# A change to a kernel

A Trainium2 kernel in raw Bass. Each change is traced through the code before it is run; then its result is given, and at the end why.

## The inputs

From the reference program:

~~~python
kernel_name = 'mk_adj_resnorm_d4_adj_r2_406b77'
~~~

The reference program's inputs, by name, type and shape:

~~~text
x: float32 [128, 128, 256]
adj: float32 [128, 128, 128]
nodemask: bool [128, 128]
L0_gnn_W_qkv: float32 [256, 1536]
L0_gnn_W_out: float32 [512, 256]
L0_gnn_b_out: float32 [256]
L1_gnn_W: float32 [256, 512]
L2_gnn_Wv: float32 [256, 256]
L2_gnn_bv: float32 [256]
L2_gnn_aw: float32 [512, 1]
L2_gnn_ab: float32 [1]
L2_gnn_Wk: float32 [3, 256, 256]
L2_gnn_bk: float32 [3, 256]
L3_gnn_W: float32 [256, 256]
L3_gnn_a: float32 [512, 1]
~~~

## The kernel

This version passes the check below. Parts that the changes do not touch are left out, as marked.

~~~python
from contextlib import ExitStack
import concourse.bass as bass
from concourse import mybir
F32 = mybir.dt.float32
BF16 = mybir.dt.bfloat16
F16 = mybir.dt.float16
U8 = mybir.dt.uint8
ALU = mybir.AluOpType
ACT = mybir.ActivationFunctionType
AX = mybir.AxisListType
B = 128
N = 128
D = 256
KT = D // 128
# ... lines 15 to 26 left out
def wait(eng, sem, count):
    if not isinstance(count, int) or count > 0:
        eng.wait_ge(sem, count)
class Chain:
# ... lines 31 to 39 left out
    def settle(self, count):
        self.eng.wait_ge(self.sem, count)
    def link(self, ins):
        self.settle(self.mark(ins))
# ... lines 44 to 52 left out
def program(nc, x, adj, adj_t, nodemask, w_qkv, w_out, b_out, w1_t, wv, bv, aw, ab, wk, bk, w3, a3, out):
    with ExitStack() as top:
        x_res = top.enter_context(nc.sbuf_tensor("x_res", [N, B, D], F32))
        ident = top.enter_context(nc.sbuf_tensor("ident", [128, 128], F32))
# ... lines 57 to 63 left out
def tools(nc, tag):
    ctx = ExitStack()
    def sb(name, shape, dt=F32):
        return ctx.enter_context(nc.sbuf_tensor(f"{tag}_{name}", shape, dt))
    def bank(name):
        return ctx.enter_context(nc.psum_tensor(f"{tag}_ps_{name}", [128, BANK], F32))
    return ctx, sb, bank
def layer0(nc, x_res, ident, consts, x, adj, nodemask, w_qkv, w_out, b_out):
# ... lines 72 to 74 left out
    ctx, sb, bank = tools(nc, "a")
    with ctx:
        w_raw = x_res[:, B - KT * 3 * INNER // D:B, :].rearrange("p g d -> p (g d)").rearrange("p (k c) -> p k c", k=KT)
# ... lines 78 to 93 left out
        xT_hi = sb("xT_hi", [128, KT, 2 * N], F16)
        xT_lo = sb("xT_lo", [128, KT, 2 * N], F16)
# ... lines 96 to 117 left out
        ps_score = [bank(f"score{i}") for i in range(2)]
        ps_probT, ps_ctx = bank("probT"), bank("ctx")
        ps_out = [bank(f"out{i}") for i in range(2)]
        ps_proj = [bank(f"proj{i}") for i in range(2)]
        sem = lambda name: ctx.enter_context(nc.semaphore(f"a_{name}"))
# ... lines 123 to 138 left out
        def there(t, r):
            return not isinstance(t, int) or 2 * t + r < GROUPS
        def copied(eng, m, chunk):
            who, k = COPY[chunk]
            wait(eng, projA if who == "A" else projD, PER[who] * m + k)
        block = nc.Block()
        with block:
            @block.sync
            def _(sp):
                cols = w_qkv.rearrange("(k p) (h i d) -> p k i h d", p=128, i=3, d=DH)
                for k in range(KT):
# ... lines 150 to 154 left out
                def load(t):
                    for p in range(2):
                        m = 2 * t + p
                        wait(sp, xb_done, m - 1)
                        wait(sp, proj_done, 7 * (m - 2) + 1)
                        sp.dma_start(x_in[p][:], x[bass.ds(2 * m, 2)].rearrange("g n d -> n g d")).then_inc(x_loaded[p], 16)
                        wait(sp, gate_done, m - 1)
# ... lines 162 to 165 left out
            def _(pool):
# ... lines 167 to 173 left out
                def add_bias(t, r):
# ... lines 175 to 178 left out
                    wait(pool, res_done, 2 * m - 2)
                    nc.gpsimd.tensor_tensor(xb[p][:], x_in[p][:], b_bc[:].unsqueeze(1).to_broadcast([N, 2, D]), ALU.add).then_inc(xb_done, 1)
                def prepare(t, r):
# ... lines 182 to 184 left out
                    wait(pool, attn, 4 * (m - 1))
                    steps_of_gate = [(e_adj[:], adj_in[p][:], ALU.add), (gate[p][:], mrow[:], ALU.mult)]
                    if isinstance(m, int) and m == 0:
                        pool.wait_ge(tables, 1)
                    for table, op in ((row_lambda, ALU.mult), (row_uniform, ALU.add)):
                        steps_of_gate.append((gate[p][:], table[:, bass.ds(2 * m, 2)].unsqueeze(2).to_broadcast([N, 2, N]), op))
                    for i, (in0, in1, op) in enumerate(steps_of_gate):
                        last = nc.gpsimd.tensor_tensor(gate[p][:], in0, in1, op)
# ... lines 193 to 195 left out
                def rstd_of(g, p):
                    wait(pool, var_done, g + 1)
                    nc.gpsimd.tensor_tensor(rstd[p][:], veps[p][:], minus_half[:], ALU.pow).then_inc(rstd_done, 1)
                def spread(t, r):
                    pool.wait_ge(x_most_done, 2 * t + r + 1)
                    nc.gpsimd.tensor_tensor(x_least[:], x_most[:], headroom[:], ALU.mult)
# ... lines 202 to 224 left out
            def _(act):
                def copy_chunk(t, r, chunk):
# ... lines 227 to 229 left out
                    if chunk == X:
                        act.wait_ge(scale_done, m + 1)
                        nc.scalar.mul(xT_hi[:].rearrange("p k n -> p (k n)"), src[:], x_inv[:]).then_inc(projA, 1)
                        return
                    if chunk == KB:
                        pairs = src[:].rearrange("p (c g n) -> p c g n", c=2, g=2)
                        nc.scalar.mul(kT[p][0:64, 2:4, :, 0, :], pairs[0:64], back[p][0:64, :])
                        nc.scalar.mul(kT[p][64:128, 2:4, :, 1, :], pairs[64:128], back[p][64:128, :]).then_inc(projA, 1)
# ... lines 238 to 243 left out
                    nc.scalar.mul(dst, src[:], back[p][:]).then_inc(projA, 1)
                def exp_adj(t, r):
                    m, p, k = group(t, r)
                    act.wait_ge(adj_loaded[p], 32 * (k + 1))
                    wait(act, gate_done, m)
                    nc.scalar.copy(mrow[:], mrow_in[p][:])
                    nc.scalar.activation(e_adj[:], adj_in[p][:], ACT.Exp, scale=-1.0).then_inc(e_done, 1)
                def exp_scores(u, p):
                    act.wait_ge(max_done, u + 1)
                    for h in range(UH):
                        last = nc.scalar.activation(prob[p][:, h, :], ps_score[p][:, h * N:(h + 1) * N], ACT.Exp,
                                                    bias=negmax[p][:, h:h + 1], scale=SCALE, accum_out=rowsum[p][:, h:h + 1])
# ... lines 256 to 281 left out
            def _(dve):
# ... lines 283 to 285 left out
                setup.link(nc.vector.tensor_scalar(neg_bf[:], mask_f[:], -1.0, BIG, ALU.add, ALU.mult))
# ... lines 287 to 291 left out
                nc.vector.tensor_scalar(row_lambda[:], ps_out[0][:, 0:B], LAMBDA, None, ALU.mult)
                nc.vector.tensor_scalar(row_uniform[:], ps_out[0][:, 0:B], -LAMBDA / N, LAMBDA / N, ALU.mult, ALU.add).then_inc(tables, 1)
# ... lines 294 to 302 left out
                def scale_of(t, r):
# ... lines 304 to 307 left out
                    nc.vector.tensor_scalar(back[p][:], x_scale[:], w.scale[:], None, ALU.mult).then_inc(scale_done, 1)
                def copy_x_lo(t, r):
# ... lines 310 to 312 left out
                    nc.vector.scalar_tensor_tensor(out=xT_lo[:].rearrange(flat), in0=ps_proj[(r + X) % 2][:], scalar=x_inv[:],
                                                   in1=xT_hi[:].rearrange(flat), op0=ALU.mult, op1=ALU.subtract).then_inc(projD, 1)
                def copy_ka(t, r):
# ... lines 316 to 318 left out
                    nc.vector.tensor_scalar(kT[p][0:64, 0:2, :, 0, :], src[0:64], back[p][0:64, :], None, ALU.mult)
                    nc.vector.tensor_scalar(kT[p][64:128, 0:2, :, 1, :], src[64:128], back[p][64:128, :], None, ALU.mult).then_inc(projD, 1)
# ... lines 321 to 323 left out
                def negated(u, p, found):
                    chain.settle(found)
                    nc.vector.tensor_scalar(negmax[p][:], top4[:], -SCALE, None, ALU.mult).then_inc(max_done, 1)
                def inverse(u, p):
                    dve.wait_ge(exp_done, u + 1)
                    return chain.mark(nc.vector.reciprocal(rinv[:], rowsum[p][:]))
                def factor(g, found):
                    chain.settle(found)
                    return chain.mark(nc.vector.tensor_scalar(rinv[:], rinv[:], row_lambda[:, bass.ds(g, 1)], None, ALU.mult))
                def weigh(p, gp, gg, found):
                    chain.settle(found)
                    for h in range(UH):
                        last = nc.vector.scalar_tensor_tensor(out=prob[p][:, h, :], in0=prob[p][:, h, :], scalar=rinv[:, h:h + 1],
                                                              in1=gate[gp][:, gg, :], op0=ALU.mult, op1=ALU.add)
                    last.then_inc(attn, 1)
                def residual(g, p, gg):
                    dve.wait_ge(out_done, g + 1)
                    nc.vector.tensor_tensor(y[gg][:], ps_out[gg][:, 0:D], xb[p][:, gg, :], ALU.add).then_inc(res_done, 1)
# ... lines 342 to 345 left out
                    nc.vector.tensor_scalar(veps[gg][:], mv[gg][:, 1:2], LN_EPS, None, ALU.add).then_inc(var_done, 1)
                def norm(g, gg):
                    dve.wait_ge(rstd_done, g + 1)
                    nc.vector.tensor_scalar(x_res[:, bass.ds(g, 1), :].rearrange("p a d -> p (a d)"), y[gg][:], mv[gg][:, 0:1], rstd[gg][:],
                                            ALU.subtract, ALU.mult).then_inc(ln_done, 1)
# ... lines 351 to 357 left out
                found = factor(0, inverse(0, 0))
# ... lines 359 to 365 left out
                def body(t):
                    chain.begin(t)
                    chain.at = chain.at + prologue
                    for r in range(2):
                        n = 2 * t + r
                        for u in range(4):
# ... lines 372 to 375 left out
                            if more:
                                found = inverse(unit + 1, (u + 1) % 2)
# ... lines 378 to 417 left out
            def _(pe):
# ... lines 419 to 421 left out
                def chunk(t, r, c):
                    m, p, k = group(t, r)
                    dst = ps_proj[(r + c) % 2]
                    if c < 2:
                        who, kth = COPY[c + 5]
                        wait(pe, projA if who == "A" else projD, PER[who] * (m - 1) + kth)
                    else:
                        copied(pe, m, c - 2)
                    if c == X:
                        pe.wait_ge(x_loaded[p], 16 * (k + 1))
                        for kt in range(KT):
                            for g in range(2):
                                last = nc.tensor.transpose(dst[:, (2 * kt + g) * N:(2 * kt + g + 1) * N],
                                                           x_in[p][:, g, kt * 128:(kt + 1) * 128], ident[:])
                    elif c in (V0, V1):
                        last = split_product(nc, dst[:], [[v[:, kt, (c - V0) * N:(c - V0 + 1) * N] for kt in range(KT)] for v in (xT_hi, xT_lo)],
                                             [[v[:, kt, 2 * INNER:3 * INNER] for kt in range(KT)] for v in (w.hi, w.lo)])
                    else:
# ... lines 440 to 442 left out
                        for i in range(2):
                            columns = slice(first + i * 128, first + (i + 1) * 128)
                            last = split_product(nc, dst[:, i * 2 * N:(i + 1) * 2 * N],
                                                 [[v[:, kt, columns] for kt in range(KT)] for v in (w.hi, w.lo)],
                                                 [[v[:, kt, :] for kt in range(KT)] for v in (xT_hi, xT_lo)])
                    last.then_inc(proj_done, 1)
                def score(t, r, u):
# ... lines 450 to 454 left out
                    wait(pe, exp_done, 4 * m + u - 1)
# ... lines 456 to 463 left out
                def turn(unit, u):
                    pe.wait_ge(attn, unit + 1)
                    wait(pe, turned_sb, unit)
# ... lines 467 to 476 left out
                def body(t):
                    for r in range(2):
                        n = 2 * t + r
                        for u in range(4):
# ... lines 481 to 491 left out
                            wait(pe, ctx_lo, unit)
                            wait(pe, ctx_hi, unit)
# ... lines 494 to 506 left out
                            if u % 2 == 0:
                                wait(pe, res_done, 2 * n + gg - 1)
# ... lines 509 to 515 left out
class Norm:
    def __init__(self, nc, sb, sem, consts):
# ... lines 518 to 524 left out
        self.shift = [sb(f"shift{p}", [N, 1]) for p in range(4)]
        self.y_done, self.var_done, self.rstd_done, self.ln_done = map(sem, "y_done var_done rstd_done ln_done".split())
    MARKS = 2
    def halves(self, dve, chain, g, r):
        dve.wait_ge(self.y_done, g + 1)
        return chain.mark(self.nc.vector.bn_stats(self.stats[r][:], self.y[r][:]))
    def whole(self, chain, r):
        return chain.mark(self.nc.vector.bn_aggr(self.mv[r][:], self.stats[r][:]))
    def variance(self, chain, r, found):
        chain.settle(found)
        self.nc.vector.tensor_scalar(self.veps[r][:], self.mv[r][:, 1:2], LN_EPS, None, ALU.add).then_inc(self.var_done, 1)
    def root(self, pool, g, r):
# ... lines 537 to 539 left out
        self.nc.gpsimd.tensor_tensor(self.shift[r][:], self.mv[r][:, 0:1], self.rstd[r][:], ALU.mult)
        pool.drain()
        self.nc.gpsimd.tensor_tensor(self.shift[r][:], self.shift[r][:], self.minus_one[:], ALU.mult).then_inc(self.rstd_done, 1)
    def result(self, act, dst, g, r):
        act.wait_ge(self.rstd_done, g + 1)
        self.nc.scalar.activation(dst, self.y[r][:], ACT.Identity, bias=self.shift[r][:], scale=self.rstd[r][:]).then_inc(self.ln_done, 1)
class Split:
    def __init__(self, sb, tag, columns, groups, raw=None):
        self.raw = sb(f"{tag}_raw", [128, KT, columns]) if raw is None else raw
        self.hi = sb(f"{tag}_hi", [128, KT, columns], F16)
        self.lo = sb(f"{tag}_lo", [128, KT, columns], F16)
# ... lines 551 to 553 left out
        self.scale = sb(f"{tag}_scale", [128, n])
        self.inverse = sb(f"{tag}_inverse", [128, n])
# ... lines 556 to 559 left out
    def spread(self, nc):
        return nc.gpsimd.partition_all_reduce(self.scale[:], self.most[:], 128, bass.bass_isa.ReduceOp.max)
    def divide(self, nc, link):
        link(nc.vector.tensor_scalar(self.scale[:], self.scale[:], HEADROOM, TINY, ALU.mult, ALU.max))
        link(nc.vector.reciprocal(self.inverse[:], self.scale[:]))
        for i, (a, b) in enumerate(self.groups):
            link(nc.vector.tensor_scalar(self.hi[:, :, a:b], self.raw[:, :, a:b], self.inverse[:, i:i + 1], None, ALU.mult))
            link(nc.vector.scalar_tensor_tensor(out=self.lo[:, :, a:b], in0=self.raw[:, :, a:b], scalar=self.inverse[:, i:i + 1],
                                                in1=self.hi[:, :, a:b], op0=ALU.mult, op1=ALU.subtract))
def split_product(nc, dst, left, right):
    passes = [(kt, a, b) for kt in range(KT) for a, b in ((0, 0), (0, 1), (1, 0))]
    for i, (kt, a, b) in enumerate(passes):
        last = nc.tensor.matmul(dst, left[a][kt], right[b][kt], start=i == 0, stop=i == len(passes) - 1)
    return last
def graph_of(x_res, g):
    return x_res[:, bass.ds(g, 1), :].rearrange("p a d -> p (a d)")
class Feed:
    def __init__(self, nc, sb, sem, bank, ident, x_res, adj_t):
# ... lines 578 to 580 left out
        self.hi = [sb(f"xT_hi{p}", [128, KT, 2 * N], F16) for p in range(2)]
        self.lo = [sb(f"xT_lo{p}", [128, KT, 2 * N], F16) for p in range(2)]
        self.ps = bank("x")
        self.turned, self.hi_done, self.lo_done = map(sem, "x_turned x_hi x_lo".split())
        self.x_loaded = [sem(f"x_loaded{p}") for p in range(2)]
        self.adj_loaded = [sem(f"adj_loaded{p}") for p in range(2)]
    def load(self, sp, adj_used, per_group, after=None):
        def body(t):
            for p in range(2):
                m = 2 * t + p
                wait(sp, self.turned, m - 1)
                sp.dma_start(self.x_in[p][:], self.x_res[:, bass.ds(2 * m, 2), :]).then_inc(self.x_loaded[p], 16)
                wait(sp, adj_used, per_group * (m - 1))
# ... lines 594 to 597 left out
    def transpose(self, pe, t, q):
        m, p, k = 2 * t + q, q % 2, t + q // 2
        pe.wait_ge(self.x_loaded[p], 16 * (k + 1))
        wait(pe, self.lo_done, m)
        for kt in range(KT):
            for g in range(2):
                last = self.nc.tensor.transpose(self.ps[:, (2 * kt + g) * N:(2 * kt + g + 1) * N],
                                                self.x_in[p][:, g, kt * 128:(kt + 1) * 128], self.ident[:])
        last.then_inc(self.turned, 1)
    def copy_hi(self, act, t, q):
        act.wait_ge(self.turned, 2 * t + q + 1)
        self.nc.scalar.copy(self.hi[q % 2][:].rearrange("p k n -> p (k n)"), self.ps[:]).then_inc(self.hi_done, 1)
    def copy_lo(self, dve, t, q):
        dve.wait_ge(self.hi_done, 2 * t + q + 1)
        flat = "p k n -> p (k n)"
        self.nc.vector.tensor_tensor(self.lo[q % 2][:].rearrange(flat), self.ps[:], self.hi[q % 2][:].rearrange(flat),
                                     ALU.subtract).then_inc(self.lo_done, 1)
    def graph(self, q, p):
        return [[w[q][:, kt, p * N:(p + 1) * N] for kt in range(KT)] for w in (self.hi, self.lo)]
def there(g):
    return not isinstance(g, int) or 0 <= g < B
def layer1(nc, x_res, ident, consts, adj_t, w1_t):
    DEG_EPS = 1e-6
    ctx, sb, bank = tools(nc, "b")
    with ctx:
        sem = lambda name: ctx.enter_context(nc.semaphore(f"b_{name}"))
# ... lines 624 to 628 left out
        ps_proj = [bank(f"proj{i}") for i in range(2)]
        ps_agg = [bank(f"agg{i}") for i in range(2)]
        w_loaded, w_most, w_spread, set_up, w_ready, proj_done, proj_sb, agg_done, z_done, dve_chain = map(
            sem, "w_loaded w_most w_spread set_up w_ready proj_done proj_sb agg_done z_done dve_chain".split())
        feed = Feed(nc, sb, sem, bank, ident, x_res, adj_t)
        ln = Norm(nc, sb, sem, consts)
        with nc.Block() as block:
            @block.sync
            def _(sp):
                halves = w1_t.rearrange("(h k p) o -> p k h o", h=2, p=128)
                for h in range(2):
                    sp.dma_start(w.raw[:, :, (1 - h) * D:(2 - h) * D], halves[:, :, h, :]).then_inc(w_loaded, 16)
                feed.load(sp, agg_done, 2)
            @block.gpsimd
            def _(pool):
                pool.wait_ge(w_most, 1)
                w.spread(nc).then_inc(w_spread, 1)
                def body(t):
                    for r in range(4):
                        g = 4 * t + r
                        if there(g - 1):
                            ln.root(pool, g - 1, (r - 1) % 4)
                steps(pool, B // 4, body)
                ln.root(pool, B - 1, 3)
            @block.scalar
            def _(act):
                feed.copy_hi(act, 0, 0)
                def body(t):
                    for r in range(4):
# ... lines 658 to 661 left out
                        wait(act, z_done, g - 1)
                        nc.scalar.mul(xw[r % 2][:, :, 0:D], ps_proj[r % 2][:].rearrange("p (h d) -> p h d", h=2), w.scale[:]).then_inc(proj_sb, 1)
                        if r % 2 == 0 and there(g + 2):
                            feed.copy_hi(act, t, r // 2 + 1)
                        if there(g - 3):
                            ln.result(act, graph_of(x_res, g - 3), g - 3, (r - 3) % 4)
                steps(act, B // 4, body)
                for r in range(1, 4):
                    ln.result(act, x_res[:, B - 4 + r, :], B - 4 + r, r)
                act.wait_ge(ln.ln_done, B)
            @block.vector
            def _(dve):
                dve.wait_ge(w_loaded, 32)
                w.magnitudes(nc).then_inc(w_most, 1)
                setup = Chain(dve, set_up)
                for p in range(2):
                    setup.link(nc.vector.memset(xw[p][:, :, D:D + 1], 1.0))
                dve.wait_ge(w_spread, 1)
                w.divide(nc, setup.link)
                nc.vector.memset(deg[:], 0.0).then_inc(w_ready, 1)
                feed.copy_lo(dve, 0, 0)
                feed.copy_lo(dve, 0, 1)
                chain = Chain(dve, dve_chain, per=4 * (2 + ln.MARKS), missing=ln.MARKS)
                def body(t):
                    chain.begin(t)
# ... lines 687 to 692 stand in the diff
                            halves = ln.halves(dve, chain, g - 1, last)
                        chain.settle(floor)
                        inverse = chain.mark(nc.vector.reciprocal(rdeg[:], deg[:]))
                        if stats:
                            chain.settle(halves)
                        chain.settle(inverse)
                        nc.vector.scalar_tensor_tensor(out=z[:], in0=ps_agg[p][:, 0:D], scalar=rdeg[:], in1=xw[p][:, 1, 0:D],
                                                       op0=ALU.mult, op1=ALU.add).then_inc(z_done, 1)
                        if stats:
                            whole = ln.whole(chain, last)
                        wait(dve, ln.ln_done, g - 3)
                        dve.wait_ge(z_done, g + 1)
                        nc.vector.scalar_tensor_tensor(out=ln.y[r][:], in0=z[:], scalar=0.0, in1=graph_of(x_res, g),
# ... lines 706 to 713 stand in the diff
                chain.begin(B // 4)
                chain.settle(ln.halves(dve, chain, B - 1, 3))
                nc.vector.memset(deg[:], 0.0)
                ln.variance(chain, 3, ln.whole(chain, 3))
            @block.tensor
            def _(pe):
                def aggregate(t, r):
                    g, p, q = 4 * t + r, r % 2, r // 2 % 2
                    pe.wait_ge(proj_sb, g + 1)
                    wait(pe, z_done, g - 1)
                    if p == 0:
                        pe.wait_ge(feed.adj_loaded[q], 16 * (t + 1))
                    nc.tensor.matmul(ps_agg[p][:, 0:D + 1], feed.adj_in[q][:, p, :], xw[p][:, 0, :], start=True, stop=True).then_inc(agg_done, 1)
                feed.transpose(pe, 0, 0)
                pe.wait_ge(w_ready, 1)
                def body(t):
                    for r in range(4):
                        g, p, q = 4 * t + r, r % 2, r // 2
                        if p == 0:
                            pe.wait_ge(feed.lo_done, 2 * t + q + 1)
                        wait(pe, proj_sb, g - 1)
                        split_product(nc, ps_proj[p][:], feed.graph(q, p), [[v[:, kt, :] for kt in range(KT)] for v in (w.hi, w.lo)]).then_inc(proj_done, 1)
                        if p == 0 and there(g + 2):
                            feed.transpose(pe, t, q + 1)
# ... lines 738 to 741 left out
def layer2(nc, x_res, ident, consts, adj_t, wv, bv, aw, ab, wk, bk):
# ... lines 743 to 745 left out
    ctx, sb, bank = tools(nc, "c")
    with ctx:
        sem = lambda name: ctx.enter_context(nc.semaphore(f"c_{name}"))
        S0 = K * D
        wa = Split(sb, "wa", D + 2, [(0, D), (D, D + 2)])
        wb = Split(sb, "wb", 2 * D, [(0, 2 * D)])
        wv_sb = sb("wv", [128, KT, D])
# ... lines 753 to 757 left out
        shift = sb("shift", [128, 2])
# ... lines 759 to 761 left out
        s_col = [sb(f"s_col{p}", [N, 2]) for p in range(2)]
        logit = sb("logit", [N, N])
# ... lines 764 to 770 left out
        ps_s, ps_ay, ps_az = bank("s"), bank("ay"), bank("az")
        ps_a = [bank(f"a{i}") for i in range(2)]
        ps_b = [bank(f"b{i}") for i in range(2)]
        w_loaded, w_most, w_spread, set_up, w_ready, dve_chain = map(sem, "w_loaded w_most w_spread set_up w_ready dve_chain".split())
        a_done, b_done, y2_sb, y01_sb, y0_biased, s_done, s_turned, logit_done, leaky_done, e_done, alpha_done = map(
            sem, "a_done b_done y2_sb y01_sb y0_biased s_done s_turned logit_done leaky_done e_done alpha_done".split())
        ay_done, z_done, az_done, h_done = map(sem, "ay_done z_done az_done h_done".split())
        feed = Feed(nc, sb, sem, bank, ident, x_res, adj_t)
        ln = Norm(nc, sb, sem, consts)
        WEIGHTS = 8 * 16
        with nc.Block() as block:
            @block.sync
            def _(sp):
                wk_v = wk.rearrange("c (k p) o -> c p k o", p=128)
                sp.dma_start(wa.raw[:, :, 0:D], wk_v[2]).then_inc(w_loaded, 16)
# ... lines 786 to 792 left out
                feed.load(sp, alpha_done, 2)
            @block.gpsimd
            def _(pool):
                pool.wait_ge(w_most, 1)
                wa.spread(nc)
                wb.spread(nc).then_inc(w_spread, 1)
                pool.wait_ge(w_ready, 1)
                def body(t):
                    for r in range(4):
                        g = 4 * t + r
                        pool.wait_ge(y01_sb, g + 1)
                        nc.gpsimd.tensor_tensor(y01[r][:, 0, :], y01[r][:, 0, :], b_sum[:], ALU.add).then_inc(y0_biased, 1)
                        if there(g - 4):
                            ln.root(pool, g - 4, r)
                steps(pool, B // 4, body)
                for r in range(4):
                    ln.root(pool, B - 4 + r, r)
            @block.scalar
            def _(act):
                feed.copy_hi(act, 0, 0)
                act.wait_ge(w_ready, 1)
                def body(t):
                    for r in range(4):
                        g = 4 * t + r
                        act.wait_ge(s_done, g + 1)
                        wait(act, ay_done, g - 1)
                        nc.scalar.mul(y2[r % 2][:, 0:D], ps_a[r % 2][:, 0:D], wa.scale[:, 0:1]).then_inc(y2_sb, 1)
                        act.wait_ge(b_done, g + 1)
                        wait(act, h_done, g - 3)
                        nc.scalar.mul(y01[r][:].rearrange("p c d -> p (c d)"), ps_b[r % 2][:], wb.scale[:]).then_inc(y01_sb, 1)
                        if r % 2 == 0 and there(g + 2):
                            feed.copy_hi(act, t, r // 2 + 1)
                        if there(g - 5):
                            ln.result(act, graph_of(x_res, g - 5), g - 5, (r - 5) % 4)
                        act.wait_ge(leaky_done, g + 1)
                        wait(act, alpha_done, g - 1)
                        nc.scalar.activation(e_leaky[r % 2][:], leaky[:], ACT.Exp).then_inc(e_done, 1)
                steps(act, B // 4, body, lead=2)
                for g in range(B - 5, B):
                    ln.result(act, x_res[:, g, :], g, g % 4)
                act.wait_ge(ln.ln_done, B)
            @block.vector
            def _(dve):
                dve.wait_ge(w_loaded, WEIGHTS)
                setup = Chain(dve, set_up)
                for c in range(2):
                    for k in range(KT):
                        setup.link(nc.vector.tensor_tensor(prod[:], wv_sb[:, k, :], aw_bc[:, c, :], ALU.mult))
                        setup.link(nc.vector.reduce_sum(wa.raw[:, k, D + c:D + c + 1], prod[:], AX.X))
                wa.magnitudes(nc)
                wb.magnitudes(nc).then_inc(w_most, 1)
                setup.link(nc.vector.tensor_tensor(prod[:], aw_bc[:, 0, :], aw_bc[:, 1, :], ALU.add))
                setup.link(nc.vector.tensor_tensor(prod[:], prod[:], bv_bc[:], ALU.mult))
                setup.link(nc.vector.reduce_sum(shift[:, 0:1], prod[:], AX.X))
                setup.link(nc.vector.tensor_tensor(shift[:, 0:1], shift[:, 0:1], ab_bc[:], ALU.add))
                setup.link(nc.vector.memset(shift[:, 1:2], 0.0))
                setup.link(nc.vector.tensor_tensor(b_sum[:], bk_bc[:, 0, :], bk_bc[:, 1, :], ALU.add))
                setup.link(nc.vector.tensor_tensor(b_sum[:], b_sum[:], bk_bc[:, 2, :], ALU.add))
                for p in range(2):
                    setup.link(nc.vector.memset(y2[p][:, D:D + 1], 1.0))
                dve.wait_ge(w_spread, 1)
                wa.divide(nc, setup.link)
                wb.divide(nc, setup.link)
                nc.vector.memset(row[:], 0.0).then_inc(w_ready, 1)
                feed.copy_lo(dve, 0, 0)
                chain = Chain(dve, dve_chain, per=4 * (2 + ln.MARKS), missing=2 * 2 + 4 * ln.MARKS)
                def body(t):
                    chain.begin(t)
                    for r in range(4):
                        slot(t, r)
                    if not (isinstance(t, int) and t > 0):
                        chain.end(t)
# ... lines 865 to 874 stand in the diff
                            dve.wait_ge(feed.adj_loaded[r1 // 2], 16 * ((t if r else t - 1) + 1))
                        nc.vector.tensor_tensor(alpha[r1][:], e_leaky[1 - p][:], feed.adj_in[r1 // 2][:, 1 - p, :], ALU.mult).then_inc(alpha_done, 1)
                    if there(g - 2):
                        dve.wait_ge(ay_done, g - 1)
                        floor = chain.mark(nc.vector.tensor_scalar(row[:], ps_ay[:, D:D + 1], SUM_EPS, None, ALU.add))
                    if there(g - 3):
                        dve.wait_ge(az_done, g - 2)
                        dve.wait_ge(y0_biased, g - 2)
                        nc.vector.scalar_tensor_tensor(out=h[:], in0=ps_az[:, 0:D], scalar=rrow[r3][:], in1=y01[r3][:, 0, :],
                                                       op0=ALU.mult, op1=ALU.add).then_inc(h_done, 1)
# ... lines 885 to 890 stand in the diff
                        chain.settle(inverse)
                        nc.vector.scalar_tensor_tensor(out=z[p][:], in0=ps_ay[:, 0:D], scalar=rrow[r2][:], in1=y01[r2][:, 1, :],
                                                       op0=ALU.mult, op1=ALU.add).then_inc(z_done, 1)
                    if new:
                        dve.wait_ge(s_turned, g + 1)
                        nc.vector.tensor_scalar(logit[:], ps_s[:, 0:N], s_col[p][:, 0:1], None, ALU.add).then_inc(logit_done, 1)
                    if there(g - 3):
                        if there(g - 4):
                            chain.settle(halves)
                        wait(dve, ln.ln_done, g - 6)
                        dve.wait_ge(h_done, g - 2)
                        nc.vector.scalar_tensor_tensor(out=ln.y[r3][:], in0=h[:], scalar=0.0, in1=graph_of(x_res, g - 3),
                                                       op0=ALU.max, op1=ALU.add).then_inc(ln.y_done, 1)
                    elif there(g - 4):
                        chain.settle(halves)
                        nc.vector.memset(row[:], 0.0)
                    if there(g - 4):
                        whole = ln.whole(chain, r4)
                    if new:
                        dve.wait_ge(logit_done, g + 1)
                        nc.vector.scalar_tensor_tensor(out=leaky[:], in0=logit[:], scalar=SLOPE, in1=logit[:],
                                                       op0=ALU.mult, op1=ALU.max).then_inc(leaky_done, 1)
                    if there(g - 4):
                        ln.variance(chain, r4, whole)
                    if new and p == 0 and there(g + 2):
                        feed.copy_lo(dve, t, r // 2 + 1)
                steps(dve, B // 4, body, lead=2)
                chain.begin(B // 4)
                for r in range(4):
                    slot(B // 4, r, new=False)
            @block.tensor
            def _(pe):
                feed.transpose(pe, 0, 0)
                pe.wait_ge(w_ready, 1)
                def product1(g, r):
                    pe.wait_ge(alpha_done, g + 1)
                    pe.wait_ge(y2_sb, g + 1)
                    wait(pe, z_done, g)
                    nc.tensor.matmul(ps_ay[:, 0:D + 1], alpha[r][:], y2[r % 2][:], start=True, stop=True).then_inc(ay_done, 1)
                def product2(g, r):
                    pe.wait_ge(z_done, g + 1)
                    wait(pe, h_done, g)
                    nc.tensor.matmul(ps_az[:, 0:D], alpha[r][:], z[r % 2][:], start=True, stop=True).then_inc(az_done, 1)
                def body(t):
                    for r in range(4):
                        g, p, q = 4 * t + r, r % 2, r // 2
                        if p == 0:
                            pe.wait_ge(feed.lo_done, 2 * t + q + 1)
                        wait(pe, y2_sb, g - 1)
                        split_product(nc, ps_a[p][:, 0:D + 2], feed.graph(q, p), [[v[:, kt, :] for kt in range(KT)] for v in (wa.hi, wa.lo)]).then_inc(a_done, 1)
                        wait(pe, y01_sb, g - 1)
                        split_product(nc, ps_b[p][:], feed.graph(q, p), [[v[:, kt, :] for kt in range(KT)] for v in (wb.hi, wb.lo)]).then_inc(b_done, 1)
                        if p == 0 and there(g + 2):
                            feed.transpose(pe, t, q + 1)
                        pe.wait_ge(s_done, g + 1)
                        wait(pe, logit_done, g)
                        nc.tensor.transpose(ps_s[:, 0:N], s_col[p][:, 1:2].to_broadcast([N, N]), ident[:]).then_inc(s_turned, 1)
# ... lines 948 to 955 left out
def layer3(nc, x_res, ident, consts, adj_t, w3, a3, out):
    SLOPE = 0.2
    NEG = -9000000000000000.0
    ctx, sb, bank = tools(nc, "d")
    with ctx:
        sem = lambda name: ctx.enter_context(nc.semaphore(f"d_{name}"))
# ... lines 962 to 964 left out
        s_col = [sb(f"s_col{p}", [N, 2]) for p in range(2)]
        penalty = [sb(f"penalty{p}", [N, 2, N]) for p in range(2)]
        logit = sb("logit", [N, N])
        leaky = [sb(f"leaky{p}", [N, N]) for p in range(2)]
        top1 = sb("top1", [N, 1])
        negmax = [sb(f"negmax{p}", [N, 1]) for p in range(2)]
        e_att = [sb(f"e_att{p}", [N, N]) for p in range(2)]
        e_sum = [sb(f"e_sum{p}", [N, 1]) for p in range(2)]
        r_sum = sb("r_sum", [N, 1])
        weight = [sb(f"weight{p}", [N, 1]) for p in range(2)]
        wh = [sb(f"wh{p}", [N, D]) for p in range(2)]
        minus1 = sb("minus1", [N, D])
        xm1 = [sb(f"xm1{p}", [N, D]) for p in range(4)]
        below = [sb(f"below{p}", [N, D]) for p in range(2)]
        e_h = [sb(f"e_h{p}", [N, D]) for p in range(2)]
# ... lines 980 to 986 stand in the diff
        w_done, s_done, s_turned, logit_done, max_done, e_done, weight_done, wh_sb, h_done, below_done, eh_done, pos_done, xm1_done, pen_done = map(
            sem, "w_done s_done s_turned logit_done max_done e_done weight_done wh_sb h_done below_done eh_done pos_done xm1_done pen_done".split())
        stored = [sem(f"stored{p}") for p in range(4)]
        feed = Feed(nc, sb, sem, bank, ident, x_res, adj_t)
        ln = Norm(nc, sb, sem, consts)
        with nc.Block() as block:
            @block.sync
            def _(sp):
                sp.dma_start(w.raw[:, :, 0:D], w3.rearrange("(k p) o -> p k o", p=128)).then_inc(w_loaded, 16)
                sp.dma_start(a_bc[:], a3.rearrange("(c o) a -> a c o", c=2).to_broadcast([128, 2, D])).then_inc(w_loaded, 16)
                feed.load(sp, pen_done, 1)
            @block.gpsimd
            def _(pool):
                nc.gpsimd.memset(minus1[:], -1.0).then_inc(minus_set, 1)
# ... lines 1001 to 1003 left out
                def store(g, r):
                    pool.wait_ge(eh_done, g + 1)
                    wait(pool, ln.ln_done, g - 3)
                    pool.wait_ge(pos_done, g + 1)
                    nc.gpsimd.tensor_tensor(ln.y[r][:], e_h[r % 2][:], pos[r % 2][:], ALU.add).then_inc(ln.y_done, 1)
                def slot(t, r, new=True):
                    g = 4 * t + r
                    if new:
                        wait(pool, pos_done, g - 3)
                        pool.wait_ge(minus_set, 1)
                        nc.gpsimd.tensor_tensor(xm1[r][:], graph_of(x_res, g), minus1[:], ALU.add).then_inc(xm1_done, 1)
                    if there(g - 2):
                        store(g - 2, (r - 2) % 4)
                    if there(g - 3):
                        ln.root(pool, g - 3, (r - 3) % 4)
                def body(t):
                    for r in range(4):
                        slot(t, r)
                steps(pool, B // 4, body, lead=2)
                for r in range(3):
                    slot(B // 4, r, new=False)
            @block.scalar
            def _(act):
                for r in range(4):
                    act.sem_inc(stored[r], 16)
                feed.copy_hi(act, 0, 0)
                def slot(t, r, new=True):
# ... lines 1031 to 1037 stand in the diff
                    if new and p == 0 and there(g + 2):
                        feed.copy_hi(act, t, r // 2 + 1)
                    if there(g - 5):
                        act.wait_ge(ln.ln_done, g - 4)
                        act.dma_start(out[bass.ds(g - 5, 1)].rearrange("a n d -> (a n) d"), o_sb[(r - 5) % 4][:]).then_inc(stored[(r - 5) % 4], 16)
                    if there(g - 4):
                        act.wait_ge(stored[r], 16 * t)
                        ln.result(act, o_sb[r][:], g - 4, r)
                    if there(g - 2):
                        act.wait_ge(below_done, g - 1)
                        wait(act, ln.y_done, g - 3)
                        nc.scalar.activation(e_h[p][:], below[p][:], ACT.Exp, scale=-1.0).then_inc(eh_done, 1)
                    if new:
                        act.wait_ge(max_done, g + 1)
                        wait(act, h_done, g - 1)
                        nc.scalar.activation(e_att[p][:], leaky[p][:], ACT.Exp, bias=negmax[p][:], accum_out=e_sum[p][:]).then_inc(e_done, 1)
                def body(t):
# ... lines 1055 to 1057 left out
                for r in range(5):
                    slot(B // 4 + r // 4, r % 4, new=False)
# ... lines 1060 to 1062 left out
            def _(dve):
                dve.wait_ge(w_loaded, 32)
                setup = Chain(dve, set_up)
                for c in range(2):
                    for k in range(KT):
                        setup.link(nc.vector.tensor_tensor(prod[:], w.raw[:, k, 0:D], a_bc[:, c, :], ALU.mult))
                        setup.link(nc.vector.reduce_sum(w.raw[:, k, D + c:D + c + 1], prod[:], AX.X))
                w.magnitudes(nc).then_inc(w_most, 1)
                dve.wait_ge(w_spread, 1)
                w.divide(nc, setup.link)
                nc.vector.memset(top1[:], 0.0).then_inc(w_ready, 1)
                feed.copy_lo(dve, 0, 0)
                chain = Chain(dve, dve_chain, per=4 * (3 + ln.MARKS), missing=1 + 3 * ln.MARKS)
                def slot(t, r, new=True):
                    g, p, q = 4 * t + r, r % 2, r // 2
# ... lines 1078 to 1099 stand in the diff
                        wait(dve, ln.y_done, g - 3)
                        dve.wait_ge(xm1_done, g - 1)
                        dve.wait_ge(below_done, g - 1)
                        nc.vector.scalar_tensor_tensor(out=pos[p][:], in0=ps_h[p][:, 0:D], scalar=0.0, in1=xm1[(r - 2) % 4][:],
                                                       op0=ALU.max, op1=ALU.add).then_inc(pos_done, 1)
# ... lines 1105 to 1111 stand in the diff
                    if there(g - 3):
                        whole = ln.whole(chain, (r - 3) % 4)
                    if new:
                        chain.settle(slope)
                        most = chain.mark(nc.vector.reduce_max(top1[:], leaky[p][:], AX.X))
                    if there(g - 3):
                        ln.variance(chain, (r - 3) % 4, whole)
                    if new:
                        chain.settle(most)
                        nc.vector.tensor_scalar(negmax[p][:], top1[:], -1.0, None, ALU.mult).then_inc(max_done, 1)
                        if p == 0 and there(g + 2):
                            feed.copy_lo(dve, t, q + 1)
                def body(t):
                    chain.begin(t)
                    for r in range(4):
                        slot(t, r)
                    if not (isinstance(t, int) and t > 0):
                        chain.end(t)
                steps(dve, B // 4, body)
                chain.begin(B // 4)
                for r in range(3):
                    slot(B // 4, r, new=False)
            @block.tensor
            def _(pe):
                feed.transpose(pe, 0, 0)
                pe.wait_ge(w_ready, 1)
                def product(g, p):
# ... lines 1139 to 1156 stand in the diff
                product(B - 1, 1)
def kernel(**inputs):
    import concourse.bacc as _bacc
    import numpy as _np
    from concourse import mybir as _mybir
    from concourse.bass_utils import run_bass_kernel_spmd as _run
    a = {k: _np.asarray(v) for k, v in inputs.items()}
    laid = {
        "x": a["x"],
        "adj": a["adj"],
        "adj_t": a["adj"].transpose(2, 0, 1),
        "nodemask": a["nodemask"],
        "w_qkv": a["L0_gnn_W_qkv"],
        "w_out": a["L0_gnn_W_out"],
# ... lines 1171 to 1191 left out
~~~

## The check

Each version is built for the chip and then run in the instruction-level simulator with its race detector on. The run must end, and the outputs must be finite and agree with the reference within bounds. A version can fail by a data race, a semaphore race, a deadlock, NaN or inf, wrong values, a read of memory that it has not written, or a refusal by the build. The simulator fills memory that was never written with NaN and refuses most reads of bytes that still belong to an earlier tile.

## Change 1, to the kernel above

~~~diff
--- before.py
+++ after.py
@@ -687,6 +687,8 @@
                     for r in range(4):
                         g, p, last = 4 * t + r, r % 2, (r - 1) % 4
                         stats = there(g - 1)
+                        if p == 1 and there(g + 3):
+                            feed.copy_lo(dve, t, r // 2 + 2)
                         dve.wait_ge(agg_done, g + 1)
                         floor = chain.mark(nc.vector.tensor_scalar(deg[:], ps_agg[p][:, D:D + 1], DEG_EPS, None, ALU.max))
                         if stats:
@@ -706,8 +708,6 @@
                                                        op0=ALU.max, op1=ALU.add).then_inc(ln.y_done, 1)
                         if stats:
                             ln.variance(chain, last, whole)
-                        if p == 1 and there(g + 3):
-                            feed.copy_lo(dve, t, r // 2 + 2)
                     if not (isinstance(t, int) and t > 0):
                         chain.end(t)
                 steps(dve, B // 4, body)
@@ -865,10 +865,6 @@
                 def slot(t, r, new=True):
                     g, p = 4 * t + r, r % 2
                     r1, r2, r3, r4 = (r - 1) % 4, (r - 2) % 4, (r - 3) % 4, r
-                    if new:
-                        dve.wait_ge(a_done, g + 1)
-                        nc.vector.scalar_tensor_tensor(out=s_col[p][:], in0=ps_a[p][:, D:D + 2], scalar=wa.scale[:, 1:2], in1=shift[:],
-                                                       op0=ALU.mult, op1=ALU.add).then_inc(s_done, 1)
                     if there(g - 1):
                         dve.wait_ge(e_done, g)
                         if r1 % 2 == 0:
@@ -885,6 +881,10 @@
                     if there(g - 2):
                         chain.settle(floor)
                         inverse = chain.mark(nc.vector.reciprocal(rrow[r2][:], row[:]))
+                    if new:
+                        dve.wait_ge(a_done, g + 1)
+                        nc.vector.scalar_tensor_tensor(out=s_col[p][:], in0=ps_a[p][:, D:D + 2], scalar=wa.scale[:, 1:2], in1=shift[:],
+                                                       op0=ALU.mult, op1=ALU.add).then_inc(s_done, 1)
                     if there(g - 4):
                         halves = ln.halves(dve, chain, g - 4, r4)
                     if there(g - 2):
@@ -980,7 +980,7 @@
         pos = [sb(f"pos{p}", [N, D]) for p in range(2)]
         o_sb = [sb(f"o_sb{p}", [N, D]) for p in range(4)]
         ps_s = bank("s")
-        ps_w = [bank(f"w{i}") for i in range(2)]
+        ps_w = [bank(f"w{i}") for i in range(4)]
         ps_h = [bank(f"h{i}") for i in range(2)]
         w_loaded, w_most, w_spread, set_up, w_ready, minus_set, dve_chain = map(
             sem, "w_loaded w_most w_spread set_up w_ready minus_set dve_chain".split())
@@ -1031,7 +1031,7 @@
                     g, p = 4 * t + r, r % 2
                     if there(g - 1):
                         act.wait_ge(weight_done, g)
-                        nc.scalar.mul(wh[1 - p][:], ps_w[1 - p][:, 0:D], weight[1 - p][:]).then_inc(wh_sb, 1)
+                        nc.scalar.mul(wh[1 - p][:], ps_w[(r - 1) % 4][:, 0:D], weight[1 - p][:]).then_inc(wh_sb, 1)
                     if there(g - 2):
                         act.wait_ge(h_done, g - 1)
                         nc.scalar.activation(below[p][:], ps_h[p][:, 0:D], ACT.Relu, scale=-1.0).then_inc(below_done, 1)
@@ -1078,22 +1078,14 @@
                     if new and p == 0:
                         dve.wait_ge(feed.adj_loaded[q], 16 * (t + 1))
                         nc.vector.tensor_scalar(penalty[q][:], feed.adj_in[q][:], 0.5, NEG, ALU.is_le, ALU.mult).then_inc(pen_done, 1)
+                    if new:
+                        dve.wait_ge(w_done, g + 1)
+                        nc.vector.tensor_scalar(s_col[p][:], ps_w[r][:, D:D + 2], w.scale[:, 1:2], None, ALU.mult).then_inc(s_done, 1)
+                    if there(g - 3):
+                        halves = ln.halves(dve, chain, g - 3, (r - 3) % 4)
                     if there(g - 1):
                         dve.wait_ge(e_done, g)
                         inverse = chain.mark(nc.vector.reciprocal(r_sum[:], e_sum[1 - p][:]))
-                    if new:
-                        dve.wait_ge(w_done, g + 1)
-                        nc.vector.tensor_scalar(s_col[p][:], ps_w[p][:, D:D + 2], w.scale[:, 1:2], None, ALU.mult).then_inc(s_done, 1)
-                    if there(g - 1):
-                        chain.settle(inverse)
-                        nc.vector.tensor_scalar(weight[1 - p][:], r_sum[:], w.scale[:, 0:1], None, ALU.mult).then_inc(weight_done, 1)
-                    if there(g - 3):
-                        halves = ln.halves(dve, chain, g - 3, (r - 3) % 4)
-                    if new:
-                        dve.wait_ge(pen_done, 2 * t + q + 1)
-                        dve.wait_ge(s_turned, g + 1)
-                        nc.vector.scalar_tensor_tensor(out=logit[:], in0=ps_s[:, 0:N], scalar=s_col[p][:, 1:2], in1=penalty[q][:, p, :],
-                                                       op0=ALU.add, op1=ALU.add).then_inc(logit_done, 1)
                     if there(g - 2):
                         if there(g - 3):
                             chain.settle(halves)
@@ -1105,7 +1097,14 @@
                     elif there(g - 3):
                         chain.settle(halves)
                         nc.vector.memset(top1[:], 0.0)
+                    if there(g - 1):
+                        chain.settle(inverse)
+                        nc.vector.tensor_scalar(weight[1 - p][:], r_sum[:], w.scale[:, 0:1], None, ALU.mult).then_inc(weight_done, 1)
                     if new:
+                        dve.wait_ge(pen_done, 2 * t + q + 1)
+                        dve.wait_ge(s_turned, g + 1)
+                        nc.vector.scalar_tensor_tensor(out=logit[:], in0=ps_s[:, 0:N], scalar=s_col[p][:, 1:2], in1=penalty[q][:, p, :],
+                                                       op0=ALU.add, op1=ALU.add).then_inc(logit_done, 1)
                         dve.wait_ge(logit_done, g + 1)
                         slope = chain.mark(nc.vector.scalar_tensor_tensor(out=leaky[p][:], in0=logit[:], scalar=SLOPE, in1=logit[:],
                                                                           op0=ALU.mult, op1=ALU.max))
@@ -1139,18 +1138,24 @@
                     pe.wait_ge(wh_sb, g + 1)
                     wait(pe, pos_done, g - 1)
                     nc.tensor.matmul(ps_h[p][:, 0:D], e_att[p][:], wh[p][:], start=True, stop=True).then_inc(h_done, 1)
+                def project(t, r):
+                    g, q = 4 * t + r, r // 2
+                    if r % 2 == 0:
+                        pe.wait_ge(feed.lo_done, 2 * t + q + 1)
+                    wait(pe, wh_sb, g - 3)
+                    split_product(nc, ps_w[r % 4][:, 0:D + 2], feed.graph(q % 2, r % 2),
+                                  [[v[:, kt, :] for kt in range(KT)] for v in (w.hi, w.lo)]).then_inc(w_done, 1)
+                project(0, 0)
                 def body(t):
                     for r in range(4):
                         g, p, q = 4 * t + r, r % 2, r // 2
-                        if p == 0:
-                            pe.wait_ge(feed.lo_done, 2 * t + q + 1)
-                        wait(pe, wh_sb, g - 1)
-                        split_product(nc, ps_w[p][:, 0:D + 2], feed.graph(q, p), [[v[:, kt, :] for kt in range(KT)] for v in (w.hi, w.lo)]).then_inc(w_done, 1)
-                        if p == 0 and there(g + 2):
-                            feed.transpose(pe, t, q + 1)
                         pe.wait_ge(s_done, g + 1)
                         wait(pe, logit_done, g)
                         nc.tensor.transpose(ps_s[:, 0:N], s_col[p][:, 0:1].to_broadcast([N, N]), ident[:]).then_inc(s_turned, 1)
+                        if there(g + 1):
+                            project(t, r + 1)
+                        if p == 0 and there(g + 2):
+                            feed.transpose(pe, t, q + 1)
                         if there(g - 1):
                             product(g - 1, 1 - p)
                 steps(pe, B // 4, body)
~~~

### Trace

1. The hunks in diff order.
 - 687/706 (layer1 DVE): `feed.copy_lo(dve, t, r // 2 + 2)` moves from the end of an odd slot to its start. It touches `feed.lo`, bank `x`, `hi_done`, `lo_done`.
 - 865/885 (layer2 DVE): the `s_col` instruction and its `a_done` wait move behind the `rrow` reciprocal. It touches `s_col[p]`, `ps_a[p]`, `s_done`.
 - 980 (layer3): `ps_w` goes from 2 to 4 banks.
 - 1031 (ACT): `wh` reads `ps_w[(r - 1) % 4]`.
 - 1078/1105 (DVE): new slot order is `s_col`, `halves`, `inverse`, `pos`, `weight`, `logit`, `leaky`. It was `inverse`, `s_col`, `weight`, `halves`, `logit`, `pos`, `leaky`.
 - 1139 (PE): `project` runs one graph ahead, and the feed transpose follows it.

2. Layer1: can the early `copy_lo` starve itself? In slot g=4t+1 it waits `hi_done` ≥ 2t+3, that is ACT's `copy_hi(t, 2)` in ACT slot 4t+2.
 - That ACT slot shows `wait(act, z_done, g - 1)` = 4t+1. The z of graph 4t was made in DVE slot 4t.
 - PE's transpose of pair 2t+2 waits `lo_done` ≥ 2t+2, met by pair 2t+1 copied in slot 4t-1 or in the prologue.
 - PE's product 4t+2 waits `proj_sb` ≥ 4t+1, from ACT slot 4t.
 - The load of that pair follows an adj wait of `agg_done` ≥ 4t, already reached.
 - For g=4t+3, ACT slot 4t+4 needs `z_done` ≥ 4t+3. Graph 4t+2 supplies it one DVE slot earlier.
 Lines 658 to 661 and 738 to 741 are left out; no printed wait closes a cycle.

3. Layer1 overwrite: `lo[0]` for pair 2t+2 replaces data that PE reads for graphs 4t and 4t+1. The old spot sat behind `agg_done`. The new one sits behind `hi_done`, which follows `self.turned`, raised by a transpose that PE issues after product 4t+2. The Trainium skill's TensorE page says MATMULs start and complete in program order, so those reads are finished. At t=31 `there(g + 3)` is false for r=1 (128) and r=3 (130), so no extra copy appears.

4. Layer2: `s_done` now comes after the waits `e_done` ≥ g, `ay_done` ≥ g-1 and `az_done` ≥ g-2. PE waits `s_done` ≥ g+1 in slot g. Does PE make ay(g-2) only after that wait? The calls of `product1` and `product2` are in lines 948 to 955, left out, so their slot is not visible and no fault can be rested on it. The other waits are met: e(g-1) follows `leaky_done` g from DVE slot g-1, and `y0_biased` g-2 comes from Pool slot g-3. ACT still reads `ps_a` only behind `act.wait_ge(s_done, g + 1)`, so the two readers of that bank stay ordered. `s_col[p]` was last read by the logit of g-2, and slot g-2 waited on `logit_done` for it.

5. Layer3 banks: `ps_s` 1, `ps_w` 4, `ps_h` 2, `feed.ps` 1, which makes 8 of 8. The space fits exactly.
 Indices: `project` writes `ps_w[r % 4]`; DVE reads `ps_w[r]`; ACT reads `ps_w[(r - 1) % 4]` for graph g-1. For r=0 that is bank 3, the bank of the preceding graph. `project(t, 4)` gives bank 0, `graph(0, 0)` and `lo_done` ≥ 2t+3, which is pair 2t+2. Reuse waits `wh_sb` ≥ g-3, which is the read of graph g-4.

6. PE order in layer3: `project(0, 0)` needs `lo_done` ≥ 1, from the `copy_lo(dve, 0, 0)` before the loop. PE slot 0 then waits `s_done` ≥ 1, which DVE slot 0 gives after `w_done` ≥ 1. Slot 1's `project(0, 2)` needs `lo_done` ≥ 2, from the end of DVE slot 0, whose transpose sits in PE slot 0. No cycle here.

7. Chain marks in layer3: halves is now marked before inverse, still 5 per full slot, with `missing=1 + 3 * MARKS` = 7 for the first trip. `settle(halves)` followed by `settle(inverse)` rises. The counts agree.

8. DVE against ACT in layer3: each moved item needs its partner's position. The `pos` block, under `if there(g - 2)`, has `dve.wait_ge(below_done, g - 1)`. `weight`, with `.then_inc(weight_done, 1)`, now stands after it. ACT's slot begins:
 `if there(g - 1): act.wait_ge(weight_done, g)`, then the `wh` mul, then
 `if there(g - 2): act.wait_ge(h_done, g - 1)` and the Relu with `.then_inc(below_done, 1)`.
 The question is which slot's weight ACT needs before it can produce the value `pos` waits for.

9. By hand.
 - DVE slot 0: no `pos`, no `weight`.
 - DVE slot 1: `there(-1)` is false, so there is no `pos`; `weight` of graph 0 raises `weight_done` to 1. ACT slot 1 passes with `weight_done` ≥ 1 and writes `wh[0]`; it makes no `below`.
 - DVE slot 2: `s_col`, no halves (`there(-1)` false), `inverse` of graph 1 after `e_done` ≥ 2, then `pos` of graph 0 waits `below_done` ≥ 1.
 - ACT slot 2: first `act.wait_ge(weight_done, 2)`. The second increment is the weight of graph 1, which DVE issues in slot 2 after `pos`.
 `below_done` stays 0 because its first increment is ACT slot 2's Relu, behind that wait. DVE waits for ACT and ACT waits for DVE. Both queues issue in order, so neither gets past its wait.

10. Could another increment rescue it? `weight_done` is raised only at the `weight` line, once per slot with `there(g - 1)`. `below_done` is raised only at the Relu. In the old order `weight` came before the `below_done` wait in the same slot, so ACT could proceed. The general slot repeats it: `pos` needs `below_done` g-1, ACT needs `weight_done` g first, and DVE offers g only after `pos`.

11. Weighing. Layers 1 and 2 show no fault in printed lines, apart from the unseen PE tail of layer2. The layer3 cycle at slot 2 is closed by printed lines on every schedule and does not depend on timing. The forecast is a hang in layer3, between DVE at `below_done` and ACT at `weight_done`, before any output of the final layer is stored.

Verdict before the run: it deadlocks (chance of passing: 2 in 100).

### Result

The version deadlocked.

~~~text
DeadlockException: Deadlock detected!
simulate(): machine quiescent with 15 timeline(s) still parked — deadlock:
  Core 0: DVE waits for ACT, ACT waits for DVE.
  The program has branches, so an instruction said to be still to come may never run.
  Core 0: DVE is stuck at I-5488 (TensorScalarPtr, kernel.py:1095): d_below_done (Sem205) is 0 and must be >= 1. ACT I-5119 (Activation, kernel.py:1037) would add 1, but comes 1 instruction after I-5117, where ACT is stuck; 15 more instructions would add to it.
  Core 0: ACT is stuck at I-5117 (Activation, kernel.py:1034): d_weight_done (Sem202) is 1 and must be >= 2. DVE I-5490 (TensorScalarPtr, kernel.py:1102) would add 1, but comes 1 instru
~~~

## Trying a fix

Step 9 found it. DVE line 1095 needs `d_below_done` 1 but has 0; ACT line 1034 needs `d_weight_done` 2 but has 1, and DVE line 1102 would add it. The message breaks off after that instruction. The `weight` instruction must precede the `pos` block again.

~~~diff
--- before.py
+++ after.py
@@ -1087,4 +1087,6 @@
                         dve.wait_ge(e_done, g)
                         inverse = chain.mark(nc.vector.reciprocal(r_sum[:], e_sum[1 - p][:]))
+                        chain.settle(inverse)
+                        nc.vector.tensor_scalar(weight[1 - p][:], r_sum[:], w.scale[:, 0:1], None, ALU.mult).then_inc(weight_done, 1)
                     if there(g - 2):
                         if there(g - 3):
@@ -1098,7 +1100,4 @@
                         chain.settle(halves)
                         nc.vector.memset(top1[:], 0.0)
-                    if there(g - 1):
-                        chain.settle(inverse)
-                        nc.vector.tensor_scalar(weight[1 - p][:], r_sum[:], w.scale[:, 0:1], None, ALU.mult).then_inc(weight_done, 1)
                     if new:
                         dve.wait_ge(pen_done, 2 * t + q + 1)
~~~

In slot g `weight_done` reaches g before DVE waits for `below_done` g-1, so ACT can write `wh` and then `below`. The marks stay at five per full slot with 7 missing at first. `settle(halves)` now follows the higher `settle(inverse)`, but the halves mark came first on the same queue. The main remaining risk is a fault in layer3 that the early stop hid, such as in the project-ahead order; its printed waits show no cycle. Chance of passing: 90 in 100.

The patched version passed the check.

The run confirms that the reordered layer3 completes and passes the check; the patched version was not run on a chip. The patch cures the fault by restoring the needed order. It gives up one part of the change: `pos` no longer stands between `inverse` and `weight`. ACT's slot is another place to mend: its Relu waits only for `h_done`, so it could stand ahead of the `weight_done` wait. No hunk was tested alone, so none is proven separately.

## Why change 1 failed

Two engines that issue in order must not each hold the increment that the other waits for behind a wait that only the other's held increment can meet. The same holds for a cycle through more engines. Before the change, `weight` stood ahead of the `below_done` wait in the same DVE slot, which let ACT reach its Relu.

The rule comes from the code and the message, and from the statement on the Trainium skill's TensorE page that the ScalarE and VectorE queues are strict FIFO. By that rule a chip would hang too (not run).

The trace in hindsight. The cause named is the true one. Steps 8 to 10 decided it, and they hold: step 9 ran slots 0 to 2 by hand, and step 10 checked that each semaphore has one raising line.

Step 4 left open whether layer2's later `s_done` could block PE, since the `product1` and `product2` calls are left out. The hang arose in layer3, and the patched version keeps that move and passes, so no such hang showed in the simulator. Step 2 had a similar gap over left-out lines and is settled alike. The bank count of 8 and the chain count of 7 missing marks recount correctly.

To carry over. When instructions are reordered on one in-order engine, list each semaphore the later instruction raises and each wait now in front of it, then check whether that increment is needed, by the partner engine or by any engine it depends on, before that wait can be satisfied, from the first trip where both run.
